# A change to a kernel

A Trainium2 kernel in raw Bass. Each change is traced through the code before it is run; then its result is given, and at the end why.

## The inputs

From the reference program:

~~~python
kernel_name = 'mk_prb_d1_jaxref_r8_60b734'
~~~

The reference program's inputs, by name, type and shape:

~~~text
L0_attn_hidden_states: float32 [1, 1024, 512]
L0_attn_q_a_w: float32 [512, 192]
L0_attn_q_a_norm_w: float32 [192]
L0_attn_q_b_w: float32 [192, 6144]
L0_attn_kv_a_w: float32 [512, 128]
L0_attn_kv_a_norm_w: float32 [64]
L0_attn_kv_b_w: float32 [64, 8192]
L0_attn_o_w: float32 [4096, 512]
L0_attn_idx_wq_w: float32 [512, 2048]
L0_attn_idx_wk_w: float32 [512, 128]
L0_attn_idx_weights_w: float32 [512, 16]
L0_ffn_router_w: float32 [8, 512]
L0_ffn_router_b: float32 [8]
L0_ffn_A: float32 [8, 16, 512]
L0_ffn_Bm: float32 [8, 512, 16]
~~~

## The kernel

This version passes the check below. Parts that the changes do not touch are left out, as marked.

~~~python
from contextlib import ExitStack
import numpy as np
import concourse.bass as bass
from concourse import mybir
F32 = mybir.dt.float32
F16 = mybir.dt.float16
ALU = mybir.AluOpType
ACT = mybir.ActivationFunctionType
AX = mybir.AxisListType
P = 128
S, HID = 1024, 512
NT = S // P
KT = HID // P
H, NOPE, ROPE, VD = 32, 128, 64, 128
NP = H // 2
QR, KVR = 192, 64
IH, ID, TOPK = 16, 128, 128
E, R = 8, 16
EPS = 1e-5
SCALING = 8.0 / R
C_Q, C_KV, C_IW, C_R, C_H = 0, QR, QR + KVR + ROPE, QR + KVR + ROPE + IH, QR + KVR + ROPE + IH + E
CW = C_H + E * R
# ... lines 23 to 25 left out
X_S, W_S, IQ_S, QL_S, WQ_S, Q_S, K_S = 64.0, 128.0, 32.0, 32.0, 64.0, 16.0, 16.0
PR_S, O_S, WVO_S, HW_S, B_S = 1024.0, 16.0, 256.0, 32.0, 128.0
OUT_S = O_S * WVO_S
assert HW_S * B_S == OUT_S
ORDER = [7, 0, 6, 1, 5, 2, 4, 3]
GROUPS = [[7, 6], [5, 4], [3, 2, 1]]
CH = 512
ARENA = 15040
def block_kernel(nc, x, wcat, wik, wiq, qbT, wkT, wvT, qpe, ow, bm, qnorm, kvnorm, rbias,
                 cosq, sinq, cosk, sink, ident_d, causal_d, out):
    with ExitStack() as ctx:
        def sb(name, shape, dt=F32):
            return ctx.enter_context(nc.sbuf_tensor(name, shape, dt))
        def sem(name):
            return ctx.enter_context(nc.semaphore(name))
        big = sb("big", [P, 2, NP, S], F16)
        iq = big[:, :, 0:IH, :]
        w1hi = sb("w1hi", [P, NP, 256], F16)
        w1lo = sb("w1lo", [P, NP, 256], F16)
        w2s = sb("w2s", [P, NP, 256], F16)
# ... lines 46 to 49 left out
        keyT = sb("keyT", [P, 2, 2, S], F16)
        val = sb("val", [P, 2, NT, KVR], F16)
        qlT = sb("qlT", [P, 4, S], F16)
        hwT = sb("hwT", [P, 2, S], F16)
        bmp = sb("bmp", [P, 2, HID], F16)
        ikT = sb("ikT", [P, 2, S], F16)
        ident = sb("ident", [P, P])
# ... lines 57 to 59 left out
        arena = sb("arena", [P, ARENA])
        def view(at, n, dt=F32):
            words = n if dt == F32 else n // 2
            assert at + words <= ARENA
            v = arena[:, at:at + words]
            return v if dt == F32 else v.bitcast(dt)
        half0 = big[:, 0, :, :].rearrange("p a b -> p (a b)")
        half1 = big[:, 1, :, :].rearrange("p a b -> p (a b)")
        x_sb = half0[:, 0:2 * NT * HID].bitcast(F32).rearrange("p (t d) -> p t d", t=NT)
        xn = half0[:, 8192:8192 + 4 * HID].bitcast(F32).rearrange("p (u d) -> p u d", u=2)
        wc = half1[:, 0:2 * KT * CW].bitcast(F32).rearrange("p (k n) -> p k n", k=KT)
        wcp = half1[:, 2 * KT * CW:4 * KT * CW].rearrange("p (s k n) -> p s k n", s=2, k=KT)
        wk32 = half1[:, 4 * KT * CW:4 * KT * CW + 2 * KT * ID].bitcast(F32).rearrange("p (k n) -> p k n", k=KT)
        bm32 = half1[:, 4 * KT * CW + 2 * KT * ID:4 * KT * CW + 2 * KT * ID + 2 * HID].bitcast(F32)
# ... lines 74 to 78 left out
        kc = view(o + 2048, NT * 192).rearrange("p (t n) -> p t n", t=NT)
        tmp = view(o + 2048 + 1536, NT * QR).rearrange("p (t n) -> p t n", t=NT)
        o += 2048 + 1536 + 1536
        sqd = kc[:, 0, :]
        wq32 = view(o, 2 * HID).rearrange("p (u k n) -> p u k n", u=2, k=KT)
        wqp = view(o + 1024, 4 * HID, F16).rearrange("p (u s k n) -> p u s k n", u=2, s=2, k=KT)
        wikp = keyT[:, 0, 0, :].rearrange("p (s k n) -> p s k n", s=2, k=KT)
        relu_b = view(o, 2 * S).rearrange("p (u n) -> p u n", u=2)
# ... lines 87 to 93 stand in the diff
        raw = view(4096, S)
        swp = view(4096 + S, S)
        rt = view(6144, S)
        pr = view(7168, 4 * S).rearrange("p (u k) -> p u k", u=4)
        pT = view(11264, 4 * S, F16).rearrange("p (u s k) -> p u s k", u=2, s=2)
        op = view(13312, NT * P).rearrange("p (k r) -> p k r", k=NT)
        xr = view(0, 2 * HID).rearrange("p (u n) -> p u n", u=2)
# ... lines 101 to 108 left out
        st = small[:, 0:NT * 6].rearrange("p (t n) -> p t n", t=NT)
        mv = small[:, 48:64].rearrange("p (t n) -> p t n", t=NT)
        ve = small[:, 64:72]
        sd = small[:, 72:80]
        rstd = small[:, 80:88]
# ... lines 114 to 125 left out
        rinv = small[:, 380:388]
        eps_t = small[:, 400:401]
        gwork = sb("gwork", [P, NT, 16])
        grep = sb("grep", [P, NT, 8])
# ... lines 130 to 143 stand in the diff
        pj_mm = sem("pj_mm"); pj_done = sem("pj_done")
        bar = sem("bar")
        wik_lo = sem("wik_lo")
        ik_mm = sem("ik_mm"); ik_hi = sem("ik_hi"); ik_lo = sem("ik_lo")
        ld_wq = [sem("ld_wq0"), sem("ld_wq1")]
        wq_sc = sem("wq_sc"); wq_hi = sem("wq_hi"); wq_lo = sem("wq_lo")
        iq_mm = sem("iq_mm"); iq_hi = sem("iq_hi"); iq_lo = sem("iq_lo")
        idx_init = sem("idx_init"); idx_mm = sem("idx_mm"); relu_done = sem("relu_done"); acc_done = sem("acc_done")
        tk_max = sem("tk_max"); tk_rep = sem("tk_rep"); mask_done = sem("mask_done")
        nrm = sem("nrm"); sq_done = sem("sq_done"); n_sqrt = sem("n_sqrt"); g_exp = sem("g_exp"); g_sub = sem("g_sub")
        tr_mm = sem("tr_mm"); tr_hi = sem("tr_hi"); tr_lo = sem("tr_lo"); v_hi = sem("v_hi")
        kc_done = sem("kc_done"); qn_done = sem("qn_done"); hw_done = sem("hw_done")
        ld_qw = [sem("ld_qw0"), sem("ld_qw1")]
        qw_mm = sem("qw_mm"); qw_hi = sem("qw_hi"); qw_lo = sem("qw_lo")
        s_mm = sem("s_mm"); max_done = sem("max_done"); exp_done = sem("exp_done")
        t_mm = sem("t_mm"); p_hi = sem("p_hi"); p_lo = sem("p_lo"); av_mm = sem("av_mm")
        ri_done = sem("ri_done"); o_done = sem("o_done")
        ot_mm = sem("ot_mm"); ot_hi = sem("ot_hi"); ot_lo = sem("ot_lo")
        qp_mm = sem("qp_mm"); qa_mm = sem("qa_mm"); raw_done = sem("raw_done"); qa_hi = sem("qa_hi"); qa_lo = sem("qa_lo")
        sw_done = sem("sw_done"); rot = sem("rot"); q_rot = sem("q_rot"); rope_h = sem("rope_h")
        ld_ow = [sem("ld_ow0"), sem("ld_ow1")]; vo_st = [sem("vo_st0"), sem("vo_st1")]; ld_vo = sem("ld_vo")
        rsn_done = sem("rsn_done"); pool_n = sem("pool_n"); eps_ok = sem("eps_ok"); gw_done = sem("gw_done")
        vo_mm = sem("vo_mm"); vo_hi = sem("vo_hi"); vo_lo = sem("vo_lo")
        ld_xr = [sem("ld_xr0"), sem("ld_xr1")]
        fin_mm = sem("fin_mm"); fin_done = sem("fin_done"); stored = [sem("stored0"), sem("stored1")]
        stood = {}
        def wait_alone(eng, semaphore, value):
            if eng not in stood:
                stood[eng] = sem(f"stood{len(stood)}")
            eng.wait_ge(semaphore, value).then_inc(stood[eng], 1)
        block = ctx.enter_context(nc.Block())
        ds = bass.ds
        def barrier(eng, n):
            eng.drain().then_inc(bar, 1)
            eng.wait_ge(bar, 5 * n)
# ... lines 179 to 189 left out
        for s_ in range(16):
            RING += [("T", s_, c) for c in range(NCH[s_ % 8])]
            RING += [("Q", Q_AT[s_])] if s_ in Q_AT else []
            RING += [("O", O_AT[s_])] if s_ in O_AT else []
        RING_AT = {use: n for n, use in enumerate(RING)}
        USES = len(RING)
# ... lines 196 to 210 stand in the diff
            sp.dma_start(rbs, rbias).then_inc(ld_c, 16)
            sp.dma_start(ck, cosk.rearrange("(t p) j -> p t j", p=P)).then_inc(ld_c, 16)
            sp.dma_start(sk, sink.rearrange("(t p) j -> p t j", p=P)).then_inc(ld_c, 16)
            sp.dma_start(bm32, bm).then_inc(ld_c, 16)
            sp.dma_start(cq[:], cosq).then_inc(ld_cq, 16)
            sp.dma_start(sq[:], sinq).then_inc(ld_cq, 16)
            barrier(sp, 1)
# ... lines 218 to 237 left out
                             qpe[:, :, ds(2 * p, 2), :]).then_inc(ld_qw[u], 16)
            load_qw(0, 0, True)
            load_qw(1, 1, True)
# ... lines 241 to 246 stand in the diff
                if not first:
                    wait_alone(sp, vo_mm, p - 1)
                sp.dma_start(ow_s[:, u], ow_v[:, ds(2 * p, 2), :]).then_inc(ld_ow[u], 16)
                sp.dma_start(wv_s[:, u], wvT[:, ds(2 * p, 2), :]).then_inc(ld_ow[u], 16)
            def store_vo(p, u):
# ... lines 252 to 259 stand in the diff
                load_ow(2 * i + 1, 1, False)
                store_vo(2 * i - 1, 1)
# ... lines 262 to 274 stand in the diff
                wait_alone(sp, vo_st[u], 16 * NP // 2)
            wait_alone(sp, qa_mm, 2 * NP)
            for j, w_ in enumerate((w1hi, w1lo, w2s)):
                sp.dma_start(w_[:].rearrange("p (a b) n -> p a (b n)", b=4),
                             wvo_d[4 * j:4 * j + 4].rearrange("a p n -> p a n")).then_inc(ld_vo, 16)
            wait_alone(sp, rot, 3 * NP)
# ... lines 281 to 283 left out
            barrier(sp, 3)
# ... lines 285 to 299 left out
            store(NT - 1, 1)
            for u in range(2):
                wait_alone(sp, stored[u], 16 * NT // 2)
# ... lines 303 to 309 stand in the diff
                    pe.wait_ge(xlo_done, t - 1)
                for k in range(KT):
                    last = nc.tensor.transpose(psT[u][:, k * P:(k + 1) * P], xn[:, u, k * P:(k + 1) * P], ident[:])
                last.then_inc(xT_done, 1)
            def rows_proj(t, u, first):
                pe.wait_ge(xlo_done, t + 1)
                if not first:
                    pe.wait_ge(pj_done, t - 1)
                ins = 0
                for k in range(KT):
                    for a, b in ((0, 0), (0, 1), (1, 0)):
                        last = mm(psS[u][:, 0:CW], xnT[:, a, k, ds(t * P, P)], wcp[:, b, k, :],
# ... lines 322 to 337 stand in the diff
                for k in range(KT):
                    for a, b in ((0, 0), (0, 1), (1, 0)):
                        last = mm(dst, w[:, a, k, :], xnT[:, b, k, c * CH:(c + 1) * CH],
                                  start=ins == 0, stop=ins == 3 * KT - 1)
                        ins += 1
                last.then_inc(semaphore, 1)
# ... lines 344 to 350 left out
            def idx_head(t, n, bank, job, back):
                kw = P * (t + 1)
                if back:
                    pe.wait_ge(relu_done, job - back + 1)
                for a, b in ((0, 0), (0, 1), (1, 0)):
                    for c in range(0, kw, CH):
                        w = min(CH, kw - c)
                        last = mm(bank[:, c:c + w], iq[:, a, n, t * P:(t + 1) * P], ikT[:, b, c:c + w],
                                  start=(a, b) == (0, 0), stop=(a, b) == (1, 0))
                last.then_inc(idx_mm, 1)
# ... lines 361 to 383 left out
            def qw_pair(p, u, first):
# ... lines 385 to 387 left out
                for h in range(2):
                    for k in range(2):
                        last = mm(psT[u][:, 128 * k + 64 * (1 - h):128 * k + 64 * (2 - h)],
                                  qb_s[:, u, h, 128 * k:128 * (k + 1)], wk_s[:, u, h, :], start=True, stop=True)
                last.then_inc(qw_mm, 1)
            def third_idx(n, u, first):
                for g_, t in enumerate(GROUPS[2]):
                    bank = (psS[0][:, 0:CH], psS[1][:, 0:CH], psS[0][:, CH:S])[g_]
# ... lines 396 to 403 left out
            for src, ready in ((qn[:, :, 0:P], qn_done), (qn[:, :, P:2 * P], qn_done),
# ... lines 405 to 407 left out
                for c in range(2):
                    if job >= 2:
                        pe.wait_ge(tr_lo, job - 1)
                    else:
                        pe.wait_ge(qw_lo, 4 * NP)
                    for j in range(4):
# ... lines 414 to 419 stand in the diff
                if not first:
                    pe.wait_ge(vo_lo, p - 1)
                for h in range(2):
                    last = mm(psT[u][64 * h:64 * (h + 1), :], wv_s[:, u, h, :], ow_s[:, u, h, :], start=True, stop=True)
                last.then_inc(vo_mm, 1)
            for u in range(2):
                vo_pair(u, u, True)
# ... lines 427 to 432 stand in the diff
                while m >= 0 and ((RING[m][0] == "O" and first) or (RING[m][0] == "Q" and last_pair)):
                    m -= 3
                if m < 0 and first:
# ... lines 436 to 438 left out
                what, at, *c = RING[m]
                if what == "T":
                    pe.wait_ge(p_lo, chunks_before(2 * p + at // 8, at % 8) + c[0] + 1)
                elif what == "O":
                    pe.wait_ge(ot_lo, 2 * p + at - 1)
                elif at < 2:
# ... lines 445 to 473 stand in the diff
                    pe.wait_ge(o_done, head)
                dst = psO[:, k * KVR:(k + 1) * KVR]
                for j in range(NB[k]):
                    for n, (a, b) in enumerate(((0, 0), (0, 1), (1, 0))):
                        last = mm(dst, pT[:, k % 2, a, j * P:(j + 1) * P], val[:, b, j, :],
                                  start=j == 0 and n == 0, stop=j == NB[k] - 1 and n == 2)
                last.then_inc(av_mm, 1)
            def out_T(bank, p, c):
                pe.wait_ge(o_done, 2 * p + 2)
                for j in range(4):
                    last = nc.tensor.transpose(bank[:, j * P:(j + 1) * P], op[:, ORDER.index(4 * c + j), :], ident[:])
                last.then_inc(ot_mm, 1)
            def pair(p, v, first, last_pair):
                for n, (what, at, *c) in enumerate(RING):
                    if what == "T":
                        h, k = at // 8, at % 8
                        if c[0] == 0:
                            if at:
                                step_end(p, v, at - 1, first, last_pair)
                            pe.wait_ge(exp_done, 16 * p + at + 1)
                        wait_bank(p, n, first, last_pair)
                        for j in range(4 * c[0], min(4 * c[0] + 4, NB[k])):
                            last = nc.tensor.transpose(psT[n % 3][:, (j % 4) * P:(j % 4 + 1) * P],
                                                       pr[:, k % 4, j * P:(j + 1) * P], ident[:])
# ... lines 498 to 504 stand in the diff
                step_end(p, v, 15, first, last_pair)
            def step_end(p, v, s, first, last_pair):
                if s + AHEAD < 16:
                    scores(p, v, s + AHEAD, False)
                elif not last_pair:
                    scores(p + 1, 1 - v, s + AHEAD - 16, False)
                if s:
# ... lines 512 to 523 stand in the diff
                pair(2 * i + 1, 1, False, False)
                pair(2 * i + 2, 0, False, False)
            pair(NP - 1, 1, False, True)
            values(H - 1, 7)
            for c in range(2):
                pe.wait_ge(p_lo, H * CPH)
                out_T(psT[c], NP - 1, c)
            barrier(pe, 3)
            pe.wait_ge(ld_vo, 80)
            def final(t, u, first):
# ... lines 534 to 539 left out
                for a, b in ((0, 0), (0, 1), (1, 0)):
                    last = mm(psS[u][:, 0:CH], hwT[:, a, rows_], bmp[:, b, :], start=False, stop=(a, b) == (1, 0))
                last.then_inc(fin_mm, 1)
            final(0, 0, True)
            final(1, 1, True)
            with pe.Fori(1, NT // 2) as i:
                final(2 * i, 0, False)
                final(2 * i + 1, 1, False)
        @block.scalar
# ... lines 549 to 574 stand in the diff
                act.wait_ge(ik_mm, c + 1)
                copy(ikT[:, 0, c * CH:(c + 1) * CH], psT[c][:], sc).then_inc(ik_hi, 1)
            rsc = IH ** -0.5 * ID ** -0.5 / (IQ_S * IQ_S)
            def iq_hi_(n, q, u, c):
                act.wait_ge(iq_mm, q + 1)
                copy(iq[:, 0, n, c * CH:(c + 1) * CH], psT[u][:], sc).then_inc(iq_hi, 1)
            def relu_head(dst, bank, t, job, back):
                kw = P * (t + 1)
                act.wait_ge(idx_mm, job + 1)
                if back:
                    act.wait_ge(acc_done, job - back + 1)
                nc.scalar.activation(dst[:, 0:kw], bank[:, 0:kw], ACT.Relu, scale=rsc).then_inc(relu_done, 1)
# ... lines 587 to 605 left out
            nc.scalar.activation(sdn[:, 0], ssq[:, 0], ACT.Sqrt, bias=eps_t, scale=1.0 / QR).then_inc(n_sqrt, 1)
            nc.scalar.activation(sdn[:, 1], ssq[:, 1], ACT.Sqrt, bias=eps_t, scale=1.0 / KVR).then_inc(n_sqrt, 1)
# ... lines 608 to 615 left out
            def third_relu(n, u, first):
                for g_, t in enumerate(GROUPS[2]):
                    bank = (psS[0][:, 0:CH], psS[1][:, 0:CH], psS[0][:, CH:S])[g_]
                    dst = (relu_b[:, 0, 0:CH], relu_b[:, 1, 0:CH], relu_b[:, 0, CH:S])[g_]
                    relu_head(dst, bank, t, 3 * n + (4 * IH + g_), 0 if first and u == 0 else 3)
                act.wait_ge(qw_mm, n + 1)
                copy(w1hi[:, n, 128:256], psT[u][:, 0:128], WQ_S).then_inc(qw_hi, 1)
                copy(w2s[:, n, 128:256], psT[u][:, 128:256], WQ_S).then_inc(qw_hi, 1)
                copy(w1hi[:, n, 0:128], pe_s[:, u, 0, :], WQ_S).then_inc(qw_hi, 1)
# ... lines 625 to 653 stand in the diff
                if j < 2:
# ... lines 655 to 665 stand in the diff
                act.wait_ge(max_done, 16 * p + s + 1)
                nc.scalar.activation(pr[:, k % 4, 0:kw], pr[:, k % 4, 0:kw], ACT.Exp, bias=nmax[:, k % 4:k % 4 + 1],
                                     scale=-1.0, accum_out=rsum[:, h, k:k + 1]).then_inc(exp_done, 1)
            def p_hi_chunk(bank, p, s, c, fresh):
# ... lines 670 to 674 left out
                copy(pT[:, k % 2, 0, c * CH:c * CH + w], bank[:, 0:w], PR_S).then_inc(p_hi, 1)
            def ot_evac(bank, p, c):
                act.wait_ge(ot_mm, 2 * p + c + 1)
                copy(big[:, 0, p, c * CH:(c + 1) * CH], bank[:], O_S / (PR_S * K_S)).then_inc(ot_hi, 1)
            def pair(p, v, first, last_pair):
                for n, (what, at, *c) in enumerate(RING):
                    if what == "T":
                        p_hi_chunk(psT[n % 3], p, at, c[0], first and at < 2)
                        if c[0] == NCH[at % 8] - 1:
                            if at + AHEAD - 1 < 16:
                                exp_step(p, at + AHEAD - 1)
# ... lines 686 to 696 stand in the diff
            with act.Fori(0, NP // 2 - 1) as i:
                pair(2 * i + 1, 1, False, False)
                pair(2 * i + 2, 0, False, False)
            pair(NP - 1, 1, False, True)
            for c in range(2):
                ot_evac(psT[c], NP - 1, c)
            barrier(act, 3)
        @block.vector
        def _(dve):
            v = nc.vector
            count = {}
            def link(ins, s=nrm):
                count[s] = count.get(s, 0) + 1
                ins.then_inc(s, 1)
# ... lines 711 to 734 stand in the diff
                v.tensor_scalar(xn[:, u, :], x_sb[:, t, :], mv[:, t, 0:1], rstd[:, ds(t, 1)],
                                ALU.subtract, ALU.mult).then_inc(xn_done, 1)
            def rows_lo(t, u):
# ... lines 738 to 751 stand in the diff
                dve.wait_ge(ik_hi, c + 1)
                low(ikT[:, 1, c * CH:(c + 1) * CH], psT[c][:], sc, ikT[:, 0, c * CH:(c + 1) * CH]).then_inc(ik_lo, 1)
            dve.wait_ge(idx_init, 2)
            def iq_lo_(n, q, u, c):
                dve.wait_ge(iq_hi, q + 1)
                cs = slice(c * CH, (c + 1) * CH)
                low(iq[:, 1, n, cs], psT[u][:], sc, iq[:, 0, n, cs]).then_inc(iq_lo, 1)
            def acc(src, t, n, job, back):
                row = bias[:, TOFF[t]:TOFF[t + 1]]
                dve.wait_ge(relu_done, job + 1)
                if back:
                    dve.wait_ge(acc_done, job - back + 1)
                v.scalar_tensor_tensor(out=row, in0=src[:, 0:P * (t + 1)], scalar=proj[:, t, ds(C_IW + n, 1)],
                                       in1=row, op0=ALU.mult, op1=ALU.add).then_inc(acc_done, 1)
# ... lines 766 to 783 left out
            def top_max(group, r, g_, rows_, done, first):
                if not first:
                    wait_alone(dve, tk_rep, len(group) * r + (done + g_ + 1 - len(group)))
                v.max(m8[:, g_], rows_[g_]).then_inc(tk_max, 1)
            def top_mark(group, r, g_, rows_, done):
                wait_alone(dve, tk_max, len(group) * r + (done + g_ + 1))
                v.match_replace(out=rows_[g_], in_to_replace=m8[:, g_], in_values=rows_[g_], imm_value=TAKEN).then_inc(tk_rep, 1)
            def mask(rows_, done):
                dve.wait_ge(tk_rep, done)
                for row in rows_:
                    v.tensor_scalar(row, row, HALF_TAKEN, NEG, ALU.is_gt, ALU.mult).then_inc(mask_done, 1)
            def rows_of(group):
                return [bias[:, TOFF[t]:TOFF[t + 1]] for t in group]
            g0, g1, g2 = GROUPS
# ... lines 798 to 831 left out
            def third(n, u, first):
# ... lines 833 to 841 left out
                low(w1lo[:, n, 128:256], psT[u][:, 0:128], WQ_S, w1hi[:, n, 128:256]).then_inc(qw_lo, 1)
                low(w2s[64:128, n, 128:256], psT[u][64:128, 128:256], WQ_S, w2s[64:128, n, 128:256]).then_inc(qw_lo, 1)
                low(w1lo[:, n, 0:128], pe_s[:, u, 0, :], WQ_S, w1hi[:, n, 0:128]).then_inc(qw_lo, 1)
                low(w2s[64:128, n, 0:128], pe_s[64:128, u, 1, :], WQ_S, w2s[64:128, n, 0:128]).then_inc(qw_lo, 1)
# ... lines 846 to 850 left out
            done3 = done + 2 * (TOPK // 8)
            mask(rows_of(g1), done3)
            dve.wait_ge(v_hi, 1)
            low(val[:, 1], kc[:, :, KVR:2 * KVR], K_S, val[:, 0])
            for job, (dh, dl, s, rows_) in enumerate((
                    (qlT[:, 0], qlT[:, 1], QL_S, P), (qlT[:, 2], qlT[:, 3], QL_S, 64), (keyT[:, 0, 0], keyT[:, 1, 0], K_S, P),
                    (keyT[:, 0, 1], keyT[:, 1, 1], K_S, P), (hwT[:, 0], hwT[:, 1], HW_S * SCALING, P))):
# ... lines 858 to 879 stand in the diff
                dve.wait_ge(qa_hi, 4 * p + 2 * j - 2)
                low(Q[64:128, v_, 1, 0, cs], bank[64:128, :], qs, Q[64:128, v_, 0, 0, cs]).then_inc(qa_lo, 1)
                low(Q[0:64, v_, 1, 1, cs], bank[0:64, :], qs, Q[0:64, v_, 0, 1, cs]).then_inc(qa_lo, 1)
            def rope_hi(p, v_):
# ... lines 884 to 889 stand in the diff
                if not fresh:
                    head = 2 * p + s // 8
                    prev = chunks_before(head, k - 3) if k >= 3 else chunks_before(head - 1, k + 5)
                    wait_alone(dve, t_mm, prev)
                    wait_alone(dve, exp_done, 16 * p + s - 3)
                wait_alone(dve, s_mm, 16 * p + s + 1)
                v.tensor_tensor_reduce(out=pr[:, k % 4, 0:kw], in0=psS[k % 2][:, 0:kw], in1=bias[:, TOFF[t]:TOFF[t + 1]],
                                       scale=-c_s, scalar=3e38, op0=ALU.add, op1=ALU.min,
                                       accum_out=nmax[:, k % 4:k % 4 + 1]).then_inc(max_done, 1)
            def p_low_chunk(bank, p, s, c):
# ... lines 900 to 902 left out
                low(pT[:, k % 2, 1, c * CH:c * CH + w], bank[:, 0:w], PR_S,
                    pT[:, k % 2, 0, c * CH:c * CH + w]).then_inc(p_lo, 1)
            def head_out(p, h):
                head = 2 * p + h
                dve.wait_ge(exp_done, 8 * head + 8)
                v.reciprocal(rinv, rsum[:, h, :]).then_inc(ri_done, 1)
# ... lines 909 to 914 left out
            def ot_low(bank, p, c):
                dve.wait_ge(ot_hi, 2 * p + c + 1)
                low(big[:, 1, p, c * CH:(c + 1) * CH], bank[:], O_S / (PR_S * K_S),
                    big[:, 0, p, c * CH:(c + 1) * CH]).then_inc(ot_lo, 1)
            def pair(p, v_, first, last_pair):
                for n, (what, at, *c) in enumerate(RING):
                    if what == "T":
                        p_low_chunk(psT[n % 3], p, at, c[0])
                        if c[0] == NCH[at % 8] - 1:
                            if at + AHEAD < 16:
                                row_max(p, at + AHEAD, first and at + AHEAD < 4)
                            elif not last_pair:
                                row_max(p + 1, at + AHEAD - 16, False)
                        if at % 8 == 0 and c[0] == NCH[0] - 1 and not (first and at == 0):
                            head_out(p if at else p - 1, 0 if at else 1)
                        if at == ROPE_AT and c[0] == NCH[at % 8] - 1 and not last_pair:
                            rope_hi(p + 1, 1 - v_)
                    elif what == "Q" and at >= 2 and not last_pair:
# ... lines 933 to 941 stand in the diff
            with dve.Fori(0, NP // 2 - 1) as i:
                pair(2 * i + 1, 1, False, False)
                pair(2 * i + 2, 0, False, False)
            pair(NP - 1, 1, False, True)
            head_out(NP - 1, 1)
            for c in range(2):
                ot_low(psT[c], NP - 1, c)
            barrier(dve, 3)
            def final(t, u, first):
# ... lines 951 to 954 left out
                v.scalar_tensor_tensor(out=res[:, u], in0=psS[u][:, 0:CH], scalar=1.0 / OUT_S, in1=xr[:, u],
                                       op0=ALU.mult, op1=ALU.add).then_inc(fin_done, 1)
# ... lines 957 to 962 left out
        def _(pool):
# ... lines 964 to 1009 left out
            for at in (0, 2 * KVR):
# ... lines 1011 to 1013 left out
                if at:
                    ins.then_inc(kc_done, 1)
                else:
                    link(ins)
            pool.wait_ge(kc_done, 1)
            pool.wait_ge(gw_done, 1)
            for t in range(NT):
                ins = mul(tmp[:, t, 0:P].rearrange("p (e r) -> p e r", e=E),
# ... lines 1022 to 1028 stand in the diff
                g.tensor_tensor(swp, swp, sq[:], ALU.mult).then_inc(rot, 1)
                g.tensor_tensor(raw, raw, cq[:], ALU.mult).then_inc(rot, 1)
                pool.wait_ge(rot, 3 * p + 2)
                if not (isinstance(p, int) and p == 0):
                    pool.wait_ge(q_rot, 2 * p)
                g.tensor_tensor(rt, raw, swp, ALU.add).then_inc(rot, 1)
                pool.wait_ge(rope_h, 2 * p + 2)
# ... lines 1036 to 1041 stand in the diff
                rope(2 * i + 1, 1)
            barrier(pool, 3)
def kernel(**inputs):
    import concourse.bacc as _bacc
# ... lines 1046 to 1088 left out
~~~

## The check

Each version is built for the chip and then run in the instruction-level simulator with its race detector on. The run must end, and the outputs must be finite and agree with the reference within bounds. A version can fail by a data race, a semaphore race, a deadlock, NaN or inf, wrong values, a read of memory that it has not written, or a refusal by the build. The simulator fills memory that was never written with NaN and refuses most reads of bytes that still belong to an earlier tile.

## Change 1, to the kernel above

~~~diff
--- before.py
+++ after.py
@@ -87,7 +87,7 @@
         qb_s = view(0, 2 * 512).rearrange("p (u h r) -> p u h r", u=2, h=2)
         wk_s = view(1024, 2 * 128).rearrange("p (u h r) -> p u h r", u=2, h=2)
         pe_s = view(1280, 2 * 256).rearrange("p (u k n) -> p u k n", u=2, k=2)
-        ow_s = view(0, 2 * 2 * HID).rearrange("p (u h n) -> p u h n", u=2, h=2)
+        ow_s = view(ARENA - 4 * HID, 2 * 2 * HID).rearrange("p (u h n) -> p u h n", u=2, h=2)
         wv_s = view(2048, 2 * P).rearrange("p (u h r) -> p u h r", u=2, h=2)
         vo_s = view(2304, 4 * HID, F16).rearrange("p (u s n) -> p u s n", u=2, s=2)
         Q = view(0, 8 * S, F16).rearrange("p (v s h q) -> p v s h q", v=2, s=2, h=2)
@@ -130,14 +130,15 @@
         gout = sb("gout", [P, NT, 16])
         qnw = sb("qnw", [P, QR])
         kvw = sb("kvw", [P, KVR])
-        ckv = w2s[:].rearrange("p a b -> p (a b)")
+        ckv = hwT[:].rearrange("p a b -> p (a b)")
         ck = ckv[:, 0:512].bitcast(F32).rearrange("p (t j) -> p t j", t=NT)
         sk = ckv[:, 512:1024].bitcast(F32).rearrange("p (t j) -> p t j", t=NT)
         psS = [ctx.enter_context(nc.psum_tensor(f"psS{u}", [P, S], F32)) for u in range(2)]
         psT = [ctx.enter_context(nc.psum_tensor(f"psT{u}", [P, CH], F32)) for u in range(3)]
         psO = ctx.enter_context(nc.psum_tensor("psO", [P, CH], F32))
+        q0_bank = [psS[j // 2][:, (j % 2) * CH:(j % 2 + 1) * CH] for j in range(4)]
         ld_x = [sem("ld_x0"), sem("ld_x1")]
-        ld_wc = sem("ld_wc"); ld_c = sem("ld_c"); ld_cq = sem("ld_cq")
+        ld_wc = sem("ld_wc"); ld_id = sem("ld_id"); ld_c = sem("ld_c"); ld_cq = sem("ld_cq")
         wc_hi = sem("wc_hi"); wc_lo = sem("wc_lo")
         st_done = sem("st_done"); ve_done = sem("ve_done"); sd_done = sem("sd_done"); rs_done = sem("rs_done")
         xn_done = sem("xn_done"); xT_done = sem("xT_done"); xhi_done = sem("xhi_done"); xlo_done = sem("xlo_done")
@@ -196,15 +197,15 @@
         assert USES % 3 == 0
         def bank_of(*use):
             return psT[RING_AT[use] % 3]
-        n_const = 9
+        n_const = 8
         @block.sync
         def _(sp):
             xv = x.rearrange("(t p) d -> p t d", p=P)
-            sp.dma_start(x_sb[:, 0:4, :], xv[:, 0:4, :]).then_inc(ld_x[0], 16)
-            sp.dma_start(x_sb[:, 4:8, :], xv[:, 4:8, :]).then_inc(ld_x[1], 16)
+            sp.dma_start(x_sb[:, 0:2, :], xv[:, 0:2, :]).then_inc(ld_x[0], 16)
+            sp.dma_start(ident[:], ident_d).then_inc(ld_id, 16)
             sp.dma_start(wc, wcat.rearrange("(k p) n -> p k n", p=P)).then_inc(ld_wc, 16)
+            sp.dma_start(x_sb[:, 2:8, :], xv[:, 2:8, :]).then_inc(ld_x[1], 16)
             sp.dma_start(wk32, wik.rearrange("(k p) n -> p k n", p=P)).then_inc(ld_c, 16)
-            sp.dma_start(ident[:], ident_d).then_inc(ld_c, 16)
             sp.dma_start(causal[:], causal_d).then_inc(ld_c, 16)
             sp.dma_start(qnw[:], qnorm).then_inc(ld_c, 16)
             sp.dma_start(kvw[:], kvnorm).then_inc(ld_c, 16)
@@ -241,6 +242,12 @@
             with sp.Fori(1, NP // 2) as i:
                 load_qw(2 * i, 0, False)
                 load_qw(2 * i + 1, 1, False)
+            def swap(p):
+                wait_alone(sp, raw_done, 2 * p + 2)
+                if not (isinstance(p, int) and p == 0):
+                    wait_alone(sp, rot, 3 * p)
+                sp.dma_start(swp[0:P:2, :], raw[1:P:2, :]).then_inc(sw_done, 16)
+                sp.dma_start(swp[1:P:2, :], raw[0:P:2, :]).then_inc(sw_done, 16)
             wait_alone(sp, qw_lo, 4 * NP)
             ow_v = ow.rearrange("(h d) n -> d h n", d=P)
             def load_ow(p, u, first):
@@ -252,8 +259,10 @@
                 wait_alone(sp, vo_lo, p + 1)
                 sp.dma_start(wvo_d[ds(p, 1)].rearrange("a p n -> (a p) n"),
                              vo_s[:, u].rearrange("p s n -> p (s n)")).then_inc(vo_st[u], 16)
+            wait_alone(sp, acc_done, 7 * IH)
             load_ow(0, 0, True)
             load_ow(1, 1, True)
+            swap(0)
             with sp.Fori(1, NP // 2) as i:
                 load_ow(2 * i, 0, False)
                 store_vo(2 * i - 2, 0)
@@ -262,13 +271,6 @@
             store_vo(NP - 2, 0)
             store_vo(NP - 1, 1)
             barrier(sp, 2)
-            def swap(p):
-                wait_alone(sp, raw_done, 2 * p + 2)
-                if not (isinstance(p, int) and p == 0):
-                    wait_alone(sp, rot, 3 * p)
-                sp.dma_start(swp[0:P:2, :], raw[1:P:2, :]).then_inc(sw_done, 16)
-                sp.dma_start(swp[1:P:2, :], raw[0:P:2, :]).then_inc(sw_done, 16)
-            swap(0)
             with sp.Fori(1, NP) as p:
                 swap(p)
             for u in range(2):
@@ -303,7 +305,7 @@
         @block.tensor
         def _(pe):
             mm = nc.tensor.matmul
-            pe.wait_ge(ld_c, 16 * n_const)
+            pe.wait_ge(ld_id, 16)
             def rows_T(t, u, first):
                 pe.wait_ge(xn_done, t + 1)
                 if not first:
@@ -322,16 +324,20 @@
                                   start=ins == 0, stop=ins == 3 * KT - 1)
                         ins += 1
                 last.then_inc(pj_mm, 1)
-            def rows_pair(i, first):
-                rows_T(2 * i, 0, first)
-                rows_T(2 * i + 1, 1, first)
+            def rows_pair(i, first, last):
+                for u in range(2):
+                    if not last:
+                        rows_T(2 * i + 2 + u, u, False)
                 if first:
                     pe.wait_ge(wc_lo, 1)
-                rows_proj(2 * i, 0, first)
-                rows_proj(2 * i + 1, 1, first)
-            rows_pair(0, True)
-            with pe.Fori(1, NT // 2) as i:
-                rows_pair(i, False)
+                for u in range(2):
+                    rows_proj(2 * i + u, u, first)
+            rows_T(0, 0, True)
+            rows_T(1, 1, True)
+            rows_pair(0, True, False)
+            with pe.Fori(1, NT // 2 - 1) as i:
+                rows_pair(i, False, False)
+            rows_pair(NT // 2 - 1, False, True)
             barrier(pe, 1)
             def indexer(dst, w, c, semaphore):
                 ins = 0
@@ -414,6 +420,31 @@
                         last = nc.tensor.transpose(psT[job % 2][:, j * P:(j + 1) * P], src[:, 4 * c + j, :], ident[:])
                     last.then_inc(tr_mm, 1)
                     job += 1
+            def q_job(bank, p, j):
+                cs = slice((j % 2) * CH, (j % 2 + 1) * CH)
+                ws = slice(128 * (j // 2), 128 * (j // 2 + 1))
+                mm(bank, w1hi[:, p, ws], qlT[:, 0, cs], start=True, stop=False)
+                mm(bank, w1hi[:, p, ws], qlT[:, 1, cs], start=False, stop=False)
+                mm(bank, w1lo[:, p, ws], qlT[:, 0, cs], start=False, stop=False)
+                mm(bank, w2s[:, p, ws], qlT[:, 2, cs], start=False, stop=False)
+                mm(bank, w2s[0:64, p, ws], qlT[0:64, 3, cs], start=False, stop=True).then_inc(qp_mm if j < 2 else qa_mm, 1)
+            def scores(p, v, s, fresh):
+                h, k = s // 8, s % 8
+                t = ORDER[k]
+                kw = P * (t + 1)
+                if s == 0:
+                    pe.wait_ge(q_rot, 2 * p + 2)
+                    pe.wait_ge(qa_lo, 4 * p + 4)
+                if not fresh:
+                    pe.wait_ge(max_done, 16 * p + s - 1)
+                for a, b in ((0, 0), (0, 1), (1, 0)):
+                    for c in range(0, kw, CH):
+                        w = min(CH, kw - c)
+                        last = mm(psS[k % 2][:, c:c + w], Q[:, v, a, h, t * P:(t + 1) * P], keyT[:, b, h, c:c + w],
+                                  start=(a, b) == (0, 0), stop=(a, b) == (1, 0))
+                last.then_inc(s_mm, 1)
+            for j in range(4):
+                q_job(q0_bank[j], 0, j)
             pe.wait_ge(tr_lo, 10)
             def vo_pair(p, u, first):
                 pe.wait_ge(ld_ow[u], 32 if first else 16 * (p - u) + 32)
@@ -427,6 +458,8 @@
             with pe.Fori(1, NP // 2) as i:
                 for u in range(2):
                     vo_pair(2 * i + u, u, False)
+            scores(0, 0, 0, True)
+            scores(0, 0, 1, True)
             barrier(pe, 2)
             def wait_bank(p, n, first, last_pair):
                 m = n - 3
@@ -445,29 +478,6 @@
                     pe.wait_ge(raw_done, 2 * p + at + 3)
                 else:
                     pe.wait_ge(qa_lo, 4 * p + 2 * at + 2)
-            def q_job(bank, p, j):
-                cs = slice((j % 2) * CH, (j % 2 + 1) * CH)
-                ws = slice(128 * (j // 2), 128 * (j // 2 + 1))
-                mm(bank[:], w1hi[:, p, ws], qlT[:, 0, cs], start=True, stop=False)
-                mm(bank[:], w1hi[:, p, ws], qlT[:, 1, cs], start=False, stop=False)
-                mm(bank[:], w1lo[:, p, ws], qlT[:, 0, cs], start=False, stop=False)
-                mm(bank[:], w2s[:, p, ws], qlT[:, 2, cs], start=False, stop=False)
-                mm(bank[:], w2s[0:64, p, ws], qlT[0:64, 3, cs], start=False, stop=True).then_inc(qp_mm if j < 2 else qa_mm, 1)
-            def scores(p, v, s, fresh):
-                h, k = s // 8, s % 8
-                t = ORDER[k]
-                kw = P * (t + 1)
-                if s == 0:
-                    pe.wait_ge(q_rot, 2 * p + 2)
-                    pe.wait_ge(qa_lo, 4 * p + 4)
-                if not fresh:
-                    pe.wait_ge(max_done, 16 * p + s - 1)
-                for a, b in ((0, 0), (0, 1), (1, 0)):
-                    for c in range(0, kw, CH):
-                        w = min(CH, kw - c)
-                        last = mm(psS[k % 2][:, c:c + w], Q[:, v, a, h, t * P:(t + 1) * P], keyT[:, b, h, c:c + w],
-                                  start=(a, b) == (0, 0), stop=(a, b) == (1, 0))
-                last.then_inc(s_mm, 1)
             def values(head, k):
                 pe.wait_ge(p_lo, chunks_before(head, k + 1))
                 if k == 0 and not (isinstance(head, int) and head == 0):
@@ -498,7 +508,7 @@
                         last.then_inc(t_mm, 1)
                     elif what == "Q" and not last_pair:
                         wait_bank(p, n, first, last_pair)
-                        q_job(psT[n % 3], p + 1, at)
+                        q_job(psT[n % 3][:], p + 1, at)
                     elif what == "O" and not first:
                         wait_bank(p, n, first, last_pair)
                         out_T(psT[n % 3], p - 1, at)
@@ -512,12 +522,6 @@
                     values(2 * p + (s - 1) // 8, (s - 1) % 8)
                 elif not first:
                     values(2 * p - 1, 7)
-            for j in range(4):
-                if j == 3:
-                    pe.wait_ge(raw_done, 1)
-                q_job(psT[j % 3], 0, j)
-            scores(0, 0, 0, True)
-            scores(0, 0, 1, True)
             scores(0, 0, 2, False)
             pair(0, 0, True, False)
             with pe.Fori(0, NP // 2 - 1) as i:
@@ -549,26 +553,30 @@
         def _(act):
             def copy(dst, src, scale):
                 return nc.scalar.activation(dst, src, ACT.Copy, scale=scale)
-            act.wait_ge(ld_wc, 16)
-            copy(wcp[:, 0], wc, W_S).then_inc(wc_hi, 1)
-            act.wait_ge(ld_c, 16 * n_const)
-            copy(wikp[:, 0], wk32, W_S).then_inc(wc_hi, 1)
-            copy(bmp[:, 0, :], bm32, B_S).then_inc(wc_hi, 1)
             act.wait_ge(ve_done, 1)
-            nc.scalar.activation(sd, ve, ACT.Sqrt).then_inc(sd_done, 1)
+            nc.scalar.activation(sd[:, 0:2], ve[:, 0:2], ACT.Sqrt).then_inc(sd_done, 1)
             def rows_hi(t, u):
                 act.wait_ge(xT_done, t + 1)
                 copy(xnT[:, 0, :, ds(t * P, P)], psT[u][:].rearrange("p (k q) -> p k q", k=KT), X_S).then_inc(xhi_done, 1)
             def rows_pj(t, u):
                 act.wait_ge(pj_mm, t + 1)
                 copy(proj[:, t, :], psS[u][:, 0:CW], 1.0 / (X_S * W_S)).then_inc(pj_done, 1)
-            def rows_pair(i):
-                rows_hi(2 * i, 0)
-                rows_hi(2 * i + 1, 1)
+            rows_hi(0, 0)
+            rows_hi(1, 1)
+            act.wait_ge(ld_wc, 16)
+            copy(wcp[:, 0], wc, W_S).then_inc(wc_hi, 1)
+            act.wait_ge(ve_done, 2)
+            nc.scalar.activation(sd[:, 2:NT], ve[:, 2:NT], ACT.Sqrt).then_inc(sd_done, 1)
+            with act.Fori(0, NT // 2 - 1) as i:
+                rows_hi(2 * i + 2, 0)
+                rows_hi(2 * i + 3, 1)
                 rows_pj(2 * i, 0)
                 rows_pj(2 * i + 1, 1)
-            with act.Fori(0, NT // 2) as i:
-                rows_pair(i)
+            act.wait_ge(ld_c, 16 * n_const)
+            copy(wikp[:, 0], wk32, W_S).then_inc(wc_hi, 1)
+            copy(bmp[:, 0, :], bm32, B_S).then_inc(wc_hi, 1)
+            rows_pj(NT - 2, 0)
+            rows_pj(NT - 1, 1)
             barrier(act, 1)
             sc = IQ_S / (X_S * W_S)
             for c in range(2):
@@ -625,29 +633,18 @@
                 copy(w2s[:, n, 0:128], pe_s[:, u, 1, :], WQ_S).then_inc(qw_hi, 1)
             act.wait_ge(wq_lo, 2 * IH)
             act.wait_ge(iq_mm, 2 * IH)
-            act.wait_ge(kc_done, 1)
             for u in range(2):
                 third_relu(u, u, True)
             with act.Fori(1, IH // 2) as i:
                 for u in range(2):
                     third_relu(2 * i + u, u, False)
+            act.wait_ge(kc_done, 1)
             copy(val[:, 0], kc[:, :, KVR:2 * KVR], K_S).then_inc(v_hi, 1)
             for job, (dst, s) in enumerate(((qlT[:, 0], QL_S), (qlT[:, 2], QL_S), (keyT[:, 0, 0], K_S),
                                             (keyT[:, 0, 1], K_S), (hwT[:, 0], HW_S * SCALING))):
                 for c in range(2):
                     act.wait_ge(tr_mm, 2 * job + c + 1)
                     copy(dst[:, c * CH:(c + 1) * CH], psT[c][:], s).then_inc(tr_hi, 1)
-            def vo_hi_(p, u, first):
-                act.wait_ge(vo_mm, p + 1)
-                if not first:
-                    act.wait_ge(vo_st[u], 8 * (p - u))
-                copy(vo_s[:, u, 0, :], psT[u][:], WVO_S).then_inc(vo_hi, 1)
-            for u in range(2):
-                vo_hi_(u, u, True)
-            with act.Fori(1, NP // 2) as i:
-                for u in range(2):
-                    vo_hi_(2 * i + u, u, False)
-            barrier(act, 2)
             qs = 1.0 / (QL_S * WQ_S)
             def q_evac(bank, p, v, j):
                 cs = slice((j % 2) * CH, (j % 2 + 1) * CH)
@@ -655,11 +652,24 @@
                     act.wait_ge(qp_mm, 2 * p + j + 1)
                     if j == 0 and not (isinstance(p, int) and p == 0):
                         act.wait_ge(rot, 3 * p)
-                    copy(raw[:, cs], bank[:], qs * Q_S).then_inc(raw_done, 1)
+                    copy(raw[:, cs], bank, qs * Q_S).then_inc(raw_done, 1)
                 else:
                     act.wait_ge(qa_mm, 2 * p + j - 1)
                     copy(Q[64:128, v, 0, 0, cs], bank[64:128, :], qs * Q_S).then_inc(qa_hi, 1)
                     copy(Q[0:64, v, 0, 1, cs], bank[0:64, :], qs * Q_S).then_inc(qa_hi, 1)
+            for j in range(4):
+                q_evac(q0_bank[j], 0, 0, j)
+            def vo_hi_(p, u, first):
+                act.wait_ge(vo_mm, p + 1)
+                if not first:
+                    act.wait_ge(vo_st[u], 8 * (p - u))
+                copy(vo_s[:, u, 0, :], psT[u][:], WVO_S).then_inc(vo_hi, 1)
+            for u in range(2):
+                vo_hi_(u, u, True)
+            with act.Fori(1, NP // 2) as i:
+                for u in range(2):
+                    vo_hi_(2 * i + u, u, False)
+            barrier(act, 2)
             def exp_step(p, s):
                 h, k = s // 8, s % 8
                 kw = P * NB[k]
@@ -686,11 +696,9 @@
                             elif not last_pair:
                                 exp_step(p + 1, at + AHEAD - 17)
                     elif what == "Q" and not last_pair:
-                        q_evac(psT[n % 3], p + 1, 1 - v, at)
+                        q_evac(psT[n % 3][:], p + 1, 1 - v, at)
                     elif what == "O" and not first:
                         ot_evac(psT[n % 3], p - 1, at)
-            for j in range(4):
-                q_evac(psT[j % 3], 0, 0, j)
             exp_step(0, 0)
             exp_step(0, 1)
             pair(0, 0, True, False)
@@ -711,24 +719,19 @@
                 dve.wait_ge(s, count[s])
             def low(dst, src, scale, hi):
                 return v.scalar_tensor_tensor(out=dst, in0=src, scalar=scale, in1=hi, op0=ALU.mult, op1=ALU.subtract)
-            for c in range(2):
+            def stats(c, a, b):
                 dve.wait_ge(ld_x[c], 16)
-                with dve.Fori(4 * c, 4 * c + 4) as t:
+                for t in range(a, b):
                     v.bn_stats(st[:, t, :], x_sb[:, t, :]).then_inc(st_done, 1)
-            dve.wait_ge(st_done, NT)
-            for t in range(NT):
-                v.bn_aggr(mv[:, t, :], st[:, t, :]).then_inc(st_done, 1)
-            dve.wait_ge(st_done, 2 * NT)
-            v.tensor_scalar(ve, mv[:, :, 1], EPS, None, ALU.add).then_inc(ve_done, 1)
-            dve.wait_ge(wc_hi, 3)
-            low(wcp[:, 1].rearrange("p k n -> p (k n)"), wc.rearrange("p k n -> p (k n)"), W_S,
-                wcp[:, 0].rearrange("p k n -> p (k n)")).then_inc(wc_lo, 1)
-            low(wikp[:, 1].rearrange("p k n -> p (k n)"), wk32.rearrange("p k n -> p (k n)"), W_S,
-                wikp[:, 0].rearrange("p k n -> p (k n)")).then_inc(wc_lo, 1)
-            low(bmp[:, 1, :], bm32, B_S, bmp[:, 0, :]).then_inc(wc_lo, 1)
-            dve.wait_ge(sd_done, 1)
-            v.reciprocal(rstd, sd).then_inc(rs_done, 1)
-            dve.wait_ge(rs_done, 1)
+                dve.wait_ge(st_done, a + b)
+                for t in range(a, b):
+                    v.bn_aggr(mv[:, t, :], st[:, t, :]).then_inc(st_done, 1)
+                dve.wait_ge(st_done, 2 * b)
+                v.tensor_scalar(ve[:, a:b], mv[:, a:b, 1], EPS, None, ALU.add).then_inc(ve_done, 1)
+            def deviations(c, a, b):
+                dve.wait_ge(sd_done, c + 1)
+                v.reciprocal(rstd[:, a:b], sd[:, a:b]).then_inc(rs_done, 1)
+                dve.wait_ge(rs_done, c + 1)
             def rows_n(t, u, first):
                 if not first:
                     dve.wait_ge(xT_done, t - 1)
@@ -738,14 +741,26 @@
                 dve.wait_ge(xhi_done, t + 1)
                 low(xnT[:, 1, :, ds(t * P, P)], psT[u][:].rearrange("p (k q) -> p k q", k=KT), X_S,
                     xnT[:, 0, :, ds(t * P, P)]).then_inc(xlo_done, 1)
-            def rows_pair(i, first):
-                rows_n(2 * i, 0, first)
-                rows_n(2 * i + 1, 1, first)
+            stats(0, 0, 2)
+            deviations(0, 0, 2)
+            rows_n(0, 0, True)
+            rows_n(1, 1, True)
+            rows_lo(0, 0)
+            rows_lo(1, 1)
+            dve.wait_ge(wc_hi, 1)
+            low(wcp[:, 1].rearrange("p k n -> p (k n)"), wc.rearrange("p k n -> p (k n)"), W_S,
+                wcp[:, 0].rearrange("p k n -> p (k n)")).then_inc(wc_lo, 1)
+            stats(1, 2, NT)
+            deviations(1, 2, NT)
+            with dve.Fori(1, NT // 2) as i:
+                rows_n(2 * i, 0, False)
+                rows_n(2 * i + 1, 1, False)
                 rows_lo(2 * i, 0)
                 rows_lo(2 * i + 1, 1)
-            rows_pair(0, True)
-            with dve.Fori(1, NT // 2) as i:
-                rows_pair(i, False)
+            dve.wait_ge(wc_hi, 3)
+            low(wikp[:, 1].rearrange("p k n -> p (k n)"), wk32.rearrange("p k n -> p (k n)"), W_S,
+                wikp[:, 0].rearrange("p k n -> p (k n)")).then_inc(wc_lo, 1)
+            low(bmp[:, 1, :], bm32, B_S, bmp[:, 0, :]).then_inc(wc_lo, 1)
             barrier(dve, 1)
             sc = IQ_S / (X_S * W_S)
             for c in range(2):
@@ -858,22 +873,6 @@
                 for c in range(2):
                     dve.wait_ge(tr_hi, 2 * job + c + 1)
                     low(dl[0:rows_, c * CH:(c + 1) * CH], psT[c][0:rows_, :], s, dh[0:rows_, c * CH:(c + 1) * CH]).then_inc(tr_lo, 1)
-            dve.wait_ge(acc_done, 7 * IH)
-            def fourth(n, u, first):
-                for g_ in range(3):
-                    top_max(g2, n, g_, rows_of(g2), done3, first and u == 0)
-                for g_ in range(3):
-                    top_mark(g2, n, g_, rows_of(g2), done3)
-                dve.wait_ge(vo_hi, n + 1)
-                low(vo_s[:, u, 1, :], psT[u][:], WVO_S, vo_s[:, u, 0, :]).then_inc(vo_lo, 1)
-            for u in range(2):
-                fourth(u, u, True)
-            with dve.Fori(1, IH // 2) as i:
-                for u in range(2):
-                    fourth(2 * i + u, u, False)
-            mask(rows_of(g2), done3 + 3 * (TOPK // 8))
-            barrier(dve, 2)
-            c_s = (NOPE + ROPE) ** -0.5 / (Q_S * K_S)
             qs = Q_S / (QL_S * WQ_S)
             def q_low(bank, p, v_, j):
                 cs = slice((j % 2) * CH, (j % 2 + 1) * CH)
@@ -884,6 +883,27 @@
                 dve.wait_ge(rot, 3 * p + 3)
                 v.tensor_copy(Q[0:64, v_, 0, 0, :], rt[0:64, :]).then_inc(rope_h, 1)
                 v.tensor_copy(Q[64:128, v_, 0, 1, :], rt[64:128, :]).then_inc(rope_h, 1)
+            for j in (2, 3):
+                q_low(q0_bank[j], 0, 0, j)
+            dve.wait_ge(acc_done, 7 * IH)
+            def fourth(n, u, first):
+                for g_ in range(3):
+                    top_max(g2, n, g_, rows_of(g2), done3, first and u == 0)
+                for g_ in range(3):
+                    top_mark(g2, n, g_, rows_of(g2), done3)
+                dve.wait_ge(vo_hi, n + 1)
+                low(vo_s[:, u, 1, :], psT[u][:], WVO_S, vo_s[:, u, 0, :]).then_inc(vo_lo, 1)
+            for u in range(2):
+                fourth(u, u, True)
+            fourth(2, 0, False)
+            fourth(3, 1, False)
+            rope_hi(0, 0)
+            with dve.Fori(2, IH // 2) as i:
+                for u in range(2):
+                    fourth(2 * i + u, u, False)
+            mask(rows_of(g2), done3 + 3 * (TOPK // 8))
+            barrier(dve, 2)
+            c_s = (NOPE + ROPE) ** -0.5 / (Q_S * K_S)
             def row_max(p, s, fresh):
                 k = s % 8
                 t, kw = ORDER[k], P * NB[k]
@@ -933,9 +953,6 @@
                         q_low(psT[n % 3], p + 1, 1 - v_, at)
                     elif what == "O" and not first:
                         ot_low(psT[n % 3], p - 1, at)
-            for j in (2, 3):
-                q_low(psT[j % 3], 0, 0, j)
-            rope_hi(0, 0)
             for s in range(3):
                 row_max(0, s, True)
             pair(0, 0, True, False)
@@ -1022,7 +1039,6 @@
                           proj[:, t, C_H:C_H + P].rearrange("p (e r) -> p e r", e=E),
                           gw[:, t, :].unsqueeze(2).broadcast_to([P, E, R]))
                 ins.then_inc(hw_done, 1)
-            barrier(pool, 2)
             pool.wait_ge(ld_cq, 32)
             def rope(p, v_):
                 pool.wait_ge(sw_done, 32 * p + 32)
@@ -1036,6 +1052,7 @@
                 g.tensor_tensor(Q[0:64, v_, 1, 0, :], rt[0:64, :], Q[0:64, v_, 0, 0, :], ALU.subtract).then_inc(q_rot, 1)
                 g.tensor_tensor(Q[64:128, v_, 1, 1, :], rt[64:128, :], Q[64:128, v_, 0, 1, :], ALU.subtract).then_inc(q_rot, 1)
             rope(0, 0)
+            barrier(pool, 2)
             rope(1, 1)
             with pool.Fori(1, NP // 2) as i:
                 rope(2 * i, 0)
~~~

### Trace

1. Hunks in order.
- `ow_s` moves from arena word 0 to `ARENA - 4 * HID` = 12992.
- `ckv` moves from `w2s` to `hwT`; `q0_bank` names the four halves of `psS`; `ld_id` is new; `n_const` goes from 9 to 8.
- SP: x is loaded as tiles 0:2 and 2:8, with `ident` on `ld_id`; `swap` moves up, and `swap(0)` runs before the vo stores; a wait `acc_done >= 7 * IH` is added.
- PE: row transposes run one pair ahead; `q_job` for pair 0 and `scores(0,0,0/1)` move before barrier 2.
- ACT: Sqrt is split, rows are reordered, the `kc_done` wait comes later, and `q_evac` for pair 0 precedes `vo_hi_`.
- DVE: `stats`/`deviations` are split, `q_low` for pair 0 is early, and `rope_hi(0, 0)` follows `fourth(3)`.
- Pool: `rope(0, 0)` precedes barrier 2.

2. Constants. Does 8 match? The `ld_c` DMAs are wk32, causal, qnw, kvw, rbs, ck, sk, bm32: eight, so 128. PE needs only `ident` in the row phase and waits `ld_id` 16. ACT still waits `ld_c` 128 before its wikp and bmp copies, hence before barrier 1. That closes it.

3. Statistics. `stats(0, 0, 2)`: two bn_stats give `st_done` 2 = a+b; two aggr give 4 = 2*b. `stats(1, 2, 8)`: six more give 10 = 2+8; six aggr give 16 = 2*8. `ve_done` reaches 1, then 2, and ACT waits 1, then 2. `sd_done` and `rs_done` follow as c+1. Columns 0:2 and 2:8 cover ve, sd and rstd before `rows_n` reads them, and each part of x is covered by its own `ld_x`.

4. Does the first phase lock up? PE does T(0), T(1), T(2) (needs `xn_done` 3, `xlo_done` 1), T(3), then `wc_lo` 1, proj(0), proj(1). DVE does n(0), n(1), lo(0), lo(1), waits `wc_hi` 1, low of wc, stats, then n(2) (`xT_done` 1), n(3), lo(2). ACT does hi(0), hi(1), the wcp copy (`wc_hi` 1), then waits `ve_done` 2, which DVE reaches after that copy. ACT's loop i=0 does hi(2), hi(3), pj(0), pj(1), and PE issues T(2), T(3) before proj(0), so each wait is fed.
Middle trip: PE i=1 does T(4) (`xlo_done` 3), T(5), proj(2) (`pj_done` 1), proj(3); ACT i=1 does hi(4), hi(5), pj(2), pj(3). Last: PE proj(6), proj(7) need `xlo_done` 7 and 8; DVE i=3 gives them, ACT's i=2 having done hi(6), hi(7). ACT then makes `wc_hi` 3 and pj(6), pj(7); DVE waits 3 after its loop. No cycle.

5. PSUM in that phase. T(2) overwrites `psT[0]` after `xlo_done` 1, which follows ACT's read through `xhi_done`. `psS[u]` is rewritten at proj(2) after `pj_done` 1. Both readers are covered.

6. `ckv` in `hwT`. The view needs 1024 of 2048 halves per partition. Who overwrites it? ACT's fifth transpose job, after `tr_mm` 9. Its source is the hw product, which Pool makes after `pool.wait_ge(kc_done, 1)`. The ready semaphore of that source stands on a line left out; `hw_done` is the one printed for it. On that reading the tables are finished with. The deleted early `kc_done` wait on ACT guarded w2s, which no longer holds the tables; the `val` copy still waits `kc_done`.

7. Arena addresses. `Q` with v=0 is 8*1024/2 halves = 2048 words, 0..2048. It covers qb_s, wk_s and pe_s (up to 1792), whose reads `qw_lo` covers; PE waits `qw_lo` 64 before the first transposes and issues the q jobs later. wv_s (2048..2304) and vo_s (2304..3328) lie outside v=0, so the vo phase can run beside it. That explains moving ow_s.
The origin `o` is left out, but the last views end at o+2048, and 4096 + 8*472 + 5120 + 2048 = 15040 = ARENA. So ow_s at 12992 seems to be exactly `relu_b`, and proj 4096..7872. `wait_alone(sp, acc_done, 7 * IH)` = 112 is the total (2+2+3 rows of 16), so relu_b is drained before the load.

8. raw, swp and rt (4096..7168) would then lie on proj, now earlier. ACT writes raw after `qp_mm` 1. PE's job 9 waited `tr_lo` 8, which DVE raises after every `acc` that reads proj (the queue is FIFO), and it needs the hw source, Pool's last use of proj. This is ordered too.

9. `q_job` operands. By `tr_lo` 8 all of qlT and keyT are written, and the weights by `qw_lo` 64; qlT[64:128, 3] is not read. The psS halves were last read by relus, which precede `acc`, which precedes `tr_lo`. The four jobs use four banks. DVE's j=2 low waits `qa_hi` 2, after both ACT copies of that bank, and j=3 waits 4.

10. Cycle across the vo stage? `scores(0,0,0)` waits `q_rot` 2 and `qa_lo` 4. Pool's rope(0) needs `sw_done` 32 and `rope_h` 2. SP's `swap(0)` needs only `raw_done` 2 and stands before its loop. DVE's `rope_hi` stands after fourth(3), needing `vo_hi` 4. ACT's vo_hi 2 and 3 need `vo_st` 16 for each slot. SP: load 2 (`vo_mm` 1), store 0 (`vo_lo` 1), load 3, store 1. The `vo_lo` counts come from fourth(0) and fourth(1), the `vo_mm` counts from PE's first two `vo_pair` calls. After that DVE waits `rot` 3, which Pool gives without DVE. Every engine then reaches barrier 2.

11. Scores in psS before the barrier. psS[0] held jobs 0 and 1, read by the raw copies; `q_rot` 2 follows `sw_done`, which follows `raw_done` 2. psS[1] held jobs 2 and 3, covered by `qa_lo` 4. Row maxima come after the barrier, and `scores(0,0,2)` waits `max_done` 1. Good.

12. The vo stores' tail. `store_vo(14)` and `store_vo(15)` read vo_s, and Q with v=1 (2048..4096) is written in pair 0. `vo_st` 128 is awaited only after the swap loop. What orders them? Only `barrier(sp, 2)` with its drain. Earlier, swap(0) was queued after those stores and every score waited on it; now it precedes them. The Trainium skill's DMA page gives no completion order for one queue, so that chain was no guarantee, and the barrier is unchanged. Whether the drain covers DMAs is not shown. In time, barrier 2, row maxima, exps and transposes lie between. This stays the residual doubt.

13. Operand legality. `q0_bank` entries are APs of [128, 512] fp32, one bank each; `psT[...][:]` is passed where `bank[:]` was dropped, and q_low slices either form. No new engine touches PSUM. Of Q, Pool's rope(0) writes only v=0. rope(1,1) stays behind barrier 2, and swap(1) waits `raw_done` 4 and `rot` 3.

14. Weighing. All counts and buffer moves close. The riskiest new access is ACT's early write of raw and Q, closed by PE's waits on `tr_lo` and `qw_lo` before the q jobs; the moved `ow_s` is closed by the `acc_done` wait. The forecast is a pass, with a data race on vo_s as the main alternative.

Verdict before the run: it passes the check (chance of passing: 80 in 100).

### Result

The version failed with a data race.

~~~text
RaceCondition: Single-core race (core 0)
WRITE(arena) without proper synchronization with prior op READ(arena) that updates vo_st0 to 128, but this WRITE only waited on vo_st0 >= 112. The prior op is SDMA packets on HWDGE queue of SP (qSPDynamicHW) engines 0,1,2,3,4,5,6,7,8,9,10,11,12,13,14,15 (#142 on engine 0).
Prior Instruction I-239 :  SP DMACopy out=[dt.float16@wvo_parts_set+1835008:[[1024, 128], [1, 1024]]] in=[dt.float16@arena_set+4608:[[30080, 128], [1, 1024]]] queue=qSPDynamicHW mode=Copy oob_is_err=True cce_op=AluOpType.bypass single_packet=False ant_dge_precooked=True  update:S[vo_st0]+=16
Current Instruction I-4521 : ACT Activation out=[dt.float16@arena_set+5120:[[30080, 64], [1, 512]]] in=[dt.float32@psT1_set:[[512, 64], [1, 512]], 0, 0.0078125, 0] func=ActivationFunctionType.Copy  update:S[qa_hi]++1
~~~

## Trying a fix

Step 12 found it: `store_vo(14, 0)` still reads `vo_s` when pair 1's `qa_hi` copy writes Q, v=1. ACT's 112 is `vo_hi_(14, 0)`'s wait, and `barrier(sp, 2)` adds none. Both `vo_st` waits for 128 must precede that barrier, covering ACT, DVE and Pool.

~~~diff
--- before.py
+++ after.py
@@ -271,9 +271,9 @@
             store_vo(NP - 2, 0)
             store_vo(NP - 1, 1)
+            for u in range(2):
+                wait_alone(sp, vo_st[u], 16 * NP // 2)
             barrier(sp, 2)
             with sp.Fori(1, NP) as p:
                 swap(p)
-            for u in range(2):
-                wait_alone(sp, vo_st[u], 16 * NP // 2)
             wait_alone(sp, qa_mm, 2 * NP)
             for j, w_ in enumerate((w1hi, w1lo, w2s)):
~~~

Eight stores per slot give 128, so SP enters barrier 2 only after all reads of `vo_s`, and every write to Q v=1 stands behind that barrier. The stores depend on nothing after it, so no deadlock arises. The later `wvo_d` loads stay behind the moved waits in SP's order. The remaining risk is a second race hidden so far, in the early raw and Q writes or on a left-out line. Chance of passing: 88 in 100.

The patched version passed the check.

The run confirms that both full `vo_st` waits ahead of `barrier(sp, 2)` end the race; the patched version was not run on a chip. The patch cures the fault, and "must precede that barrier" is too strong: the waits could also stand on ACT ahead of `q_evac` for pair 1, since the later writers of that half follow `raw_done` or `qa_hi`. It gives up the overlap of the last stores with the start of pair 0.

## Why change 1 failed

Before the change, `swap(0)` stood behind the stores, and ACT's `act.wait_ge(rot, 3 * p)` led back through Pool to `sw_done` 32. Within one ring a later packet's write follows an earlier packet's read, and both DMAs use all 16 engines.

By the Trainium skill's DMA page, only a full completion count shows a DMA done; no wait before this reuse gives one for the last stores or for a DMA queued behind them, so a chip could store overwritten weights (not run).

The trace in hindsight. Step 12 found the right bytes, semaphore and barrier, then left them as "the residual doubt". It left open whether the drain covers DMAs, and set against the doubt that "barrier 2, row maxima, exps and transposes lie between". Elapsed time is not an order. A drain waits for the issuing engine to go idle, while the store runs on the SDMA engines, so the answer "Only `barrier(sp, 2)` with its drain" names nothing that orders the stores' reads.

Step 12 also dismissed the old chain: "The Trainium skill's DMA page gives no completion order for one queue, so that chain was no guarantee". Completion order was not needed: the hazard was a store's read against a later write, and the swap's packets behind the store in every ring covered that read. The change lost that chain and put no full wait on `vo_st` in its place. The patched version supplies one.

Step 14 then wrote "All counts and buffer moves close", which is false: the reuse of `vo_s` was still open. It named other accesses as the riskiest and kept the race on `vo_s` only as the main alternative.

To carry over. When a DMA moves ahead of other DMAs on its queue, check whether its completion was what proved those others done reading their source. If it was, find another order before that SBUF source is overwritten: a full-count wait on their own semaphores, or on a DMA that stands behind them in every ring they use. For DMAs issued from SP, as here, a barrier made of engine drains is not such a wait.
